# A change to a kernel

A Trainium2 kernel in raw Bass. Each change is traced through the code before it is run; then its result is given, and at the end why.

## The inputs

The reference program's inputs, by name, type and shape:

~~~text
L0_attn_x: float32 [4, 1024, 128]
L0_attn_W_qkv_v: float32 [32, 128]
L0_attn_W_qkv_u: float32 [384, 32]
L0_attn_W_o_v: float32 [32, 128]
L0_attn_W_o_u: float32 [128, 32]
L0_ffn_gate_w1: float32 [128, 128]
L0_ffn_gate_b1: float32 [128]
L0_ffn_gate_w2: float32 [8, 128]
L0_ffn_gate_b2: float32 [8]
L0_ffn_W1: float32 [512, 128]
L0_ffn_b1: float32 [512]
L0_ffn_W2: float32 [128, 512]
L0_ffn_b2: float32 [128]
L0_ffn_TW1: float32 [8, 512, 128]
L0_ffn_Tb1: float32 [8, 512]
L0_ffn_TW2: float32 [8, 128, 512]
L0_ffn_Tb2: float32 [8, 128]
L1_attn_Wq: float32 [128, 128]
L1_attn_Wk: float32 [128, 128]
L1_attn_Wv: float32 [128, 128]
L1_ffn_Wqkv: float32 [6, 128, 3072]
L1_ffn_q_scale: float32 [6, 64]
L1_ffn_k_scale: float32 [6, 64]
L1_ffn_Wo: float32 [6, 1024, 128]
L1_ffn_ln_g: float32 [6, 128]
L1_ffn_ln_b: float32 [6, 128]
L1_ffn_W1: float32 [6, 128, 682]
L1_ffn_b1: float32 [6, 682]
L1_ffn_W2: float32 [6, 341, 128]
L1_ffn_b2: float32 [6, 128]
~~~

## The kernel

This version passes the check below. Parts that the changes do not touch are left out, as marked.

~~~python
from contextlib import ExitStack
import concourse.bass as bass
import numpy as np
from concourse import mybir
F32 = mybir.dt.float32
BF16 = mybir.dt.bfloat16
ALU = mybir.AluOpType
ACT = mybir.ActivationFunctionType
AX_X = mybir.AxisListType.X
P = 128
BATCH, SEQ, DIM = 4, 1024, 128
TOKENS = BATCH * SEQ
TILES = TOKENS // P
TPB = SEQ // P
CH = 512
CHUNKS = TOKENS // CH
HEADS = 16
HD = DIM // HEADS
RANK = 32
FF, EXPERTS = 512, 8
DEPTH, DH, WIN = 6, 64, 32
# ... lines 22 to 29 left out
GH = 4
GROUPS = BATCH * HEADS // GH
SM_SCALE = 1.0 / float(np.sqrt(np.float32(HD)))
FIRST = 1
def ds(start, n):
    return bass.ds(start, n)
def semaphores(nc, ctx, tag):
# ... lines 37 to 40 left out
    def sem(name, start=FIRST):
        taken.append(nc.alloc_semaphore(f"{tag}_{name}"))
        if start:
            nc.sync.sem_inc(taken[-1], start)
        return taken[-1]
    ctx.callback(clear)
    return sem
def layer_norm_pe(nc, pe, stat, ones, resid, sq, ln, n):
    pe.wait_ge(ln["resid"], n + 1 + FIRST)
    nc.tensor.matmul(stat[:, 0, :], ones[:, :], resid[:, :], start=True, stop=True).then_inc(ln["mean"], 1)
    pe.wait_ge(ln["sq"], n + 1 + FIRST)
    nc.tensor.matmul(stat[:, 1, :], ones[:, :], sq[:, :], start=True, stop=True).then_inc(ln["var"], 1)
def layer_norm_act(nc, act, stat, sd, eps, ln, n):
    act.wait_ge(ln["var"], n + 1 + FIRST)
    act.wait_ge(ln["inv"], n + FIRST)
    nc.scalar.activation(sd[:, :], stat[:, 1, :], ACT.Sqrt, bias=eps[:, 0:1]).then_inc(ln["sd"], 1)
def layer_norm_dve(nc, dve, stat, resid, sq, sd, out, ln, n):
    dve.wait_ge(ln["mean"], n + 1 + FIRST)
    nc.vector.tensor_tensor(resid[:, :], resid[:, :], stat[:, 0, :], ALU.subtract).then_inc(ln["cent"], 1)
    dve.wait_ge(ln["cent"], n + 1 + FIRST)
    nc.vector.tensor_tensor(sq[:, :], resid[:, :], resid[:, :], ALU.mult).then_inc(ln["sq"], 1)
    dve.wait_ge(ln["sd"], n + 1 + FIRST)
    nc.vector.reciprocal(sd[:, :], sd[:, :]).then_inc(ln["inv"], 1)
    dve.wait_ge(ln["inv"], n + 1 + FIRST)
    nc.vector.tensor_tensor(out, resid[:, :], sd[:, :], ALU.mult).then_inc(ln["out"], 1)
def build(nc, A, out_dram):
    with ExitStack() as whole:
        def keep(name, shape, dt=F32):
            return whole.enter_context(nc.sbuf_tensor(name, shape, dt))
        XT = keep("XT", [P, TOKENS])
# ... lines 71 to 76 stand in the diff
        with ExitStack() as ctx:
            loaded = semaphores(nc, ctx, "s0")("loaded", 0)
            with nc.Block() as block:
                @block.sync
# ... lines 81 to 87 stand in the diff
                    nc.vector.memset(eps[:, :], EPS)
        with ExitStack() as ctx:
            vals = ctx.enter_context(nc.sbuf_tensor("a1_vals", [P, TILES, HEADS, HD + 1], F32))
# ... lines 91 to 107 stand in the diff
            return ctx.enter_context(nc.sbuf_tensor(f"{tag}p_{name}", shape, dt))
        sem = semaphores(nc, ctx, f"{tag}p")
        KD = RANK if low_rank else DIM
        wdown = sb("wdown", [DIM, RANK])
        w = sb("w", [KD, 3 * DIM])
        src = sb("src", [KD, CH])
        part = sb("part", [P, 2, 3, CH], BF16)
        rest = sb("rest", [P, 2, 2, CH])
        p_src = ctx.enter_context(nc.psum_tensor(f"{tag}p_psrc", [P, CH], F32))
        p_qk = ctx.enter_context(nc.psum_tensor(f"{tag}p_pqk", [P, 2, CH], F32))
        p_v = ctx.enter_context(nc.psum_tensor(f"{tag}p_pv", [P, 4, DIM], F32))
        weights, down, src_ready = sem("weights", 0), sem("down"), sem("src_ready")
        projected, first, rest1 = sem("projected"), sem("first"), sem("rest1")
        second, third, v_ready, v_kept = sem("second"), sem("third"), sem("v_ready"), sem("v_kept")
        stored = [sem("q_stored", 0), sem("k_stored", 0)]
        with nc.Block() as block:
            @block.sync
            def _(sp):
                if low_rank:
                    sp.dma_start(wdown[:, :], A["qkv_down"]).then_inc(weights, 16)
                    sp.dma_start(w[:, :], A["qkv_up"]).then_inc(weights, 16)
                else:
                    sp.dma_start(w[:, 0:DIM], A["wq"]).then_inc(weights, 16)
                    sp.dma_start(w[:, DIM:2 * DIM], A["wk"]).then_inc(weights, 16)
                    sp.dma_start(w[:, 2 * DIM:3 * DIM], A["wv"]).then_inc(weights, 16)
                for c in range(CHUNKS):
# ... lines 134 to 142 left out
            def _(pe):
                pe.wait_ge(weights, 32 if low_rank else 48)
                with pe.Fori(0, CHUNKS) as c:
# ... lines 146 to 155 left out
                    for t in range(4):
                        mm = nc.tensor.matmul(p_v[:, t, :], src[:, t * P:(t + 1) * P],
# ... lines 158 to 160 left out
            def _(act):
                with act.Fori(0, CHUNKS) as c:
                    if low_rank:
                        act.wait_ge(down, c + 1 + FIRST)
                        act.wait_ge(v_ready, c + FIRST)
                        nc.scalar.copy(src[:, :], p_src[0:RANK, :]).then_inc(src_ready, 1)
                    else:
                        act.wait_ge(v_ready, c + FIRST)
                        nc.scalar.copy(src[:, :], XT[:, ds(c * CH + X0, CH)]).then_inc(src_ready, 1)
                    act.wait_ge(v_ready, c + 1 + FIRST)
                    nc.scalar.copy(vals[:, ds(c * 4, 4), :, 0:HD],
                                   p_v[:, :, :].rearrange("p t (h d) -> p t h d", h=HEADS)).then_inc(v_kept, 1)
# ... lines 173 to 191 left out
def attention(nc, A, tag, vals, attn, q_parts, k_parts, ident, causal):
    PAIRED, BUFS = 2, 3
    with ExitStack() as ctx:
        def sb(name, shape, dt=F32):
            return ctx.enter_context(nc.sbuf_tensor(f"{tag}_{name}", shape, dt))
        sem = semaphores(nc, ctx, f"{tag}")
        QS = sb("QS", [P, BUFS, GH, SEQ], BF16)
        KS = sb("KS", [P, BUFS, GH, SEQ], BF16)
# ... lines 200 to 255 left out
        with nc.Block() as block:
# ... lines 257 to 273 left out
                def copy(g, b):
                    src = vals[:, ds(g // 4 * TPB, TPB), ds(g % 4 * GH, GH), :]
                    nc.gpsimd.tensor_copy(V[b][:, :, :, 0:HD + 1], src).then_inc(v_ready, 1)
# ... lines 277 to 359 left out
            def _(pe):
# ... lines 361 to 496 left out
                dst = turned(use)
                for t in range(4):
                    mm = nc.tensor.transpose(dst[:, t, :, :].rearrange("p h d -> p (h d)"),
# ... lines 500 to 502 left out
            def _(act):
# ... lines 504 to 510 left out
                def keep_out(u, before):
                    act.wait_ge(weighted, before + 1 + FIRST)
                    act.wait_ge(o_turned, u + 1 + FIRST)
                    nc.scalar.copy(osum[:, :], p_o[:, :]).then_inc(o_kept, 1)
                def step(s, g, b):
# ... lines 516 to 518 left out
                    for pair in range(PAIRED):
# ... lines 520 to 526 left out
                        nc.scalar.activation(probs[:, s % 2, 2 * pair:2 * pair + 2, c0:CH],
                                             p_s[:, pair, :, c0:CH], ACT.Exp,
                                             scale=SM_SCALE).then_inc(exped, 1)
                act.wait_ge(ones_set, 1 + FIRST)
                rows_of(0, 0)
                for s in range(NS):
                    step(s, 0, 0)
                with act.Fori(0, (GROUPS - 1) // BUFS) as i:
                    for b in range(BUFS):
                        for s in range(NS):
# ... lines 537 to 561 stand in the diff
                def _(sp):
                    sp.dma_start(wdown[:, :], A["o_down"]).then_inc(weights, 16)
# ... lines 564 to 725 stand in the diff
    PPB = SEQ // PAIR
    PAIRS = DEPTH * PPL
    BCOLS = SEQ + 1
    KCH = [(0, P), (P, 2 * P), (2 * P, DI)]
    QH = 4
    with ExitStack() as ctx:
        def sb(name, shape, dt=F32):
            return ctx.enter_context(nc.sbuf_tensor(f"w_{name}", shape, dt))
        sem = semaphores(nc, ctx, "w")
# ... lines 735 to 737 left out
        wo = sb("wo", [P, INNER // P, DIM])
        w1 = sb("w1", [P, 2 * DI])
        w2 = sb("w2", [P, 3, DIM])
        vecs = sb("vecs", [P, 10])
        scales = sb("scales", [P, DEPTH * 4])
        rot = sb("rot", [P, 4, SEQ])
# ... lines 744 to 746 left out
        center = sb("center", [P, P])
# ... lines 748 to 754 left out
        sq = sb("sq", [P, 8, 2, PAIR])
# ... lines 756 to 775 left out
        V = sb("V", [P, 2, INNER])
# ... lines 777 to 781 left out
        rs0 = sb("rs0", [P, PAIR])
        rsh = sb("rsh", [P, PAIR])
        gl = sb("gl", [P, 3, PAIR])
        hid = sb("hid", [P, 3, PAIR])
        p_a = ctx.enter_context(nc.psum_tensor("w_pa", [P, 4, CH], F32))
        p_r = [ctx.enter_context(nc.psum_tensor(f"w_pr{j}", [P, 2, PAIR], F32)) for j in range(3)]
        p_c = ctx.enter_context(nc.psum_tensor("w_pc", [P, 2, PAIR], F32))
        UNIT_BANK = (p_r[2], p_r[0], p_r[1], p_r[2], p_r[0], p_r[1], p_r[2], p_r[0])
        N2_BANK = p_r[1]
        T_BANK = p_r[2]
        F_BANK = (p_r[0], p_r[1], p_r[2])
        RK_BANK = (p_r[0], p_r[1], p_r[2], p_r[0])
# ... lines 794 to 817 left out
        with nc.Block() as block:
# ... lines 819 to 1077 left out
                def centre(m):
                    pe.wait_ge(S["x1"], m + 1 + FIRST)
                    nc.tensor.matmul(p_c[:, 1, :], center[:, :], x1[:, 0:PAIR], start=True,
                                     stop=True).then_inc(S["cx"], 1)
                def variance(m):
                    pe.wait_ge(S["xsq"], m + 1 + FIRST)
                    nc.tensor.matmul(p_c[:, 0, :], ones[:, :], xsq[:, :], start=True, stop=True).then_inc(S["var"], 1)
# ... lines 1085 to 1159 left out
                def square(u, m):
                    act.wait_ge(S[f"read{u}"], m + 1 + FIRST)
                    if u == 0:
                        act.wait_ge(S["n2"], m + FIRST)
                    nc.scalar.square(sq[:, u, :, :], UNIT_BANK[u][:, :, :]).then_inc(S[f"sq{u}"], 1)
# ... lines 1165 to 1193 left out
                def gelu(m):
                    nc.scalar.preload_act_table(ACT.Gelu)
                    act.wait_ge(S["vecs"], m // PPL * 16 + 16)
                    act.wait_ge(S["hid"], m + FIRST)
                    for k in range(3):
                        act.wait_ge(S["f1" if k == 2 else "f0"], m + 1 + FIRST)
                        n = KCH[k][1] - KCH[k][0]
                        op = nc.scalar.activation(gl[0:n, k, :], F_BANK[k // 2][0:n, k % 2, :], ACT.Gelu,
                                                  bias=vecs[0:n, 7 + k:8 + k])
                        if k:
                            op.then_inc(S[("gl01", "gl")[k - 1]], 1)
# ... lines 1205 to 1272 left out
            def _(dve):
# ... lines 1274 to 1414 left out
                def turn(n, attend, finish, late, early):
# ... lines 1416 to 1450 left out
                    if finish:
                        gate(n - 2)
                    if late:
                        scale_k(n)
                    if finish:
                        second_residual(n - 2)
                    if early:
                        for u in range(4):
                            products(u, n + 1)
                for u in range(4):
                    products(u, 0)
                turn(0, False, False, True, True)
                turn(1, True, False, True, True)
                with nc.Fori(0, PAIRS - 4, engines=bass.OrderedEngineSet([dve.engine]), hint_back_edge=True) as i:
                    turn(i + 2, True, True, True, True)
                turn(PAIRS - 2, True, True, True, True)
# ... lines 1467 to 1507 stand in the diff
    k, q = np.arange(P)[:, None], np.arange(P)[None, :]
    causal = np.stack([ident, np.where(q > k, f32(NEG), f32(0)), np.where(k > q, f32(NEG), f32(0))], 1).astype(f32)
    r = np.arange(P) % WIN
    c = np.arange(WIN)
    before = np.where(c[None, :] < r[:, None], f32(-1e30), f32(0))
    own = np.where(c[None, :] > r[:, None], f32(-1e30), f32(0))
    pairs = SEQ // (2 * P)
    wmask = np.zeros((P, pairs, 2, 4, 2, WIN), f32)
    wmask[:, :, :, :, 0] = before[:, None, None, None]
    wmask[:, :, :, :, 1] = own[:, None, None, None]
    wmask[0:WIN, 0, 0, :, 0] = f32(-1e30)
    wmask = wmask.reshape(P, 8, 2 * P)
    notfirst = np.ones((P, pairs), f32)
    notfirst[:, 0] = 0
    center = (ident - f32(1.0 / DIM)).astype(f32)
# ... lines 1523 to 1531 left out
    half = np.arange(0, DH, 2, dtype=f32)
    inv_freq = (f32(1.0) / f32(10000.0) ** (half / f32(DH))).astype(f32)
    t = np.arange(SEQ, dtype=f32)
    freqs = (t[:, None] * inv_freq[None, :]).astype(f32)
    base = ((half + f32(0.4 * DH)) / f32(1.4 * DH)).astype(f32)
    power = ((t - SEQ // 2) / f32(WIN // 2)).astype(f32)
    scale = (base[None, :] ** power[:, None]).astype(f32)
    cos, sin = np.cos(freqs).astype(f32), np.sin(freqs).astype(f32)
    inv = f32(1.0) / scale
# ... lines 1541 to 1571 left out
    experts = np.stack([ffn(i["L0_ffn_TW1"][e], i["L0_ffn_TW2"][e], i["L0_ffn_Tb1"][e], i["L0_ffn_Tb2"][e])
                        for e in range(EXPERTS)], 1)
# ... lines 1574 to 1598 left out
    A = {k[3:]: nc.dram_tensor(k, v.shape, mybir.dt.from_np(v.dtype), kind="ExternalInput").ap()
         for k, v in arrays.items()}
    out = nc.dram_tensor("out_dram", (DIM, TOKENS), F32, kind="ExternalOutput").ap()
# ... lines 1602 to 1604 left out
~~~

## The check

Each version is built for the chip and then run in the instruction-level simulator with its race detector on. The run must end, and the outputs must be finite and agree with the reference within bounds. A version can fail by a data race, a semaphore race, a deadlock, NaN or inf, wrong values, a read of memory that it has not written, or a refusal by the build. The simulator fills memory that was never written with NaN and refuses most reads of bytes that still belong to an earlier tile.

## Change 1, to the kernel above

~~~diff
--- before.py
+++ after.py
@@ -71,6 +71,7 @@
         X0 = 0
         ident = keep("ident", [P, P])
         ones = keep("ones", [P, P])
+        center = keep("center", [P, P])
         eps = keep("eps", [P, 1])
         q_parts = nc.dram_tensor("q_parts", [BATCH * P, PARTS, SEQ], BF16, kind="Internal").ap()
         k_parts = nc.dram_tensor("k_parts", [BATCH * P, PARTS, SEQ], BF16, kind="Internal").ap()
@@ -81,7 +82,8 @@
                 def _(sp):
                     sp.dma_start(XT[:, X0:X0 + TOKENS], A["x"]).then_inc(loaded, 16)
                     sp.dma_start(ident[:, :], A["c_ident"]).then_inc(loaded, 16)
-                    sp.wait_ge(loaded, 32)
+                    sp.dma_start(center[:, :], A["c_center"]).then_inc(loaded, 16)
+                    sp.wait_ge(loaded, 48)
                 @block.vector
                 def _(dve):
                     nc.vector.memset(ones[:, :], 1.0 / DIM)
@@ -91,17 +93,17 @@
             attn = ctx.enter_context(nc.sbuf_tensor("a1_attn", [P, TILES, DIM], F32))
             project(nc, A, "a1", XT, X0, vals, q_parts, k_parts, low_rank=True)
             attention(nc, A, "a1", vals, attn, q_parts, k_parts, ident, causal=False)
-            finish(nc, A, "a1", XT, X0, attn, ident, ones, eps, low_rank=True)
-        expert_ffn(nc, A, XT, X0, ones, eps)
+            finish(nc, A, "a1", XT, X0, attn, ident, center, ones, eps, low_rank=True)
+        expert_ffn(nc, A, XT, X0, center, ones, eps)
         with ExitStack() as ctx:
             vals = ctx.enter_context(nc.sbuf_tensor("a2_vals", [P, TILES, HEADS, HD + 1], F32))
             attn = ctx.enter_context(nc.sbuf_tensor("a2_attn", [P, TILES, DIM], F32))
             project(nc, A, "a2", XT, X0, vals, q_parts, k_parts, low_rank=False)
             attention(nc, A, "a2", vals, attn, q_parts, k_parts, ident, causal=True)
-            finish(nc, A, "a2", XT, X0, attn, ident, ones, eps, low_rank=False)
+            finish(nc, A, "a2", XT, X0, attn, ident, center, ones, eps, low_rank=False)
         XS = keep("XS", [P, BATCH * (SEQ + 1)])
         windowed(nc, A, XT, ident, ones, eps, XS)
-        last_norm(nc, XT, XS, ones, eps, out_dram)
+        last_norm(nc, XT, XS, center, ones, eps, out_dram)
 def project(nc, A, tag, XT, X0, vals, q_parts, k_parts, low_rank):
     with ExitStack() as ctx:
         def sb(name, shape, dt=F32):
@@ -537,25 +539,30 @@
                             step(s, i * BUFS + (b + 1), (b + 1) % BUFS)
                 keep_out(GROUPS * 2 - 1, GROUPS * NS)
                 act.wait_ge(m_stored, (GROUPS + 1) * 48)
-def finish(nc, A, tag, XT, X0, attn, ident, ones, eps, low_rank):
+def finish(nc, A, tag, XT, X0, attn, ident, center, ones, eps, low_rank):
     with ExitStack() as ctx:
         def sb(name, shape, dt=F32):
             return ctx.enter_context(nc.sbuf_tensor(f"{tag}f_{name}", shape, dt))
+        def ps(name, shape):
+            return ctx.enter_context(nc.psum_tensor(f"{tag}f_{name}", shape, F32))
         sem = semaphores(nc, ctx, f"{tag}f")
-        stage = sb("stage", [P, CH])
-        turned = sb("turned", [P, CH])
-        low = sb("low", [RANK, CH])
+        turned = sb("turned", [P, 2, CH])
+        low = sb("low", [RANK, 2, CH])
         wdown = sb("wdown", [DIM, RANK])
         wup = sb("wup", [RANK, DIM])
-        resid, sq, sd = sb("resid", [P, CH]), sb("sq", [P, CH]), sb("sd", [P, CH])
-        p_t = ctx.enter_context(nc.psum_tensor(f"{tag}f_pt", [P, CH], F32))
-        p_low = ctx.enter_context(nc.psum_tensor(f"{tag}f_plow", [P, CH], F32))
-        p_y = ctx.enter_context(nc.psum_tensor(f"{tag}f_py", [P, CH], F32))
-        stat = ctx.enter_context(nc.psum_tensor(f"{tag}f_stat", [P, 2, CH], F32))
-        ln = {k: sem(f"ln_{k}") for k in ("resid", "mean", "sq", "var", "sd", "inv", "cent", "out")}
-        weights, staged, t_done, t_kept, low_done, low_kept, y_done = (
-            sem("weights", 0), sem("staged"), sem("t_done"), sem("t_kept"), sem("low_done"), sem("low_kept"),
-            sem("y_done"))
+        resid = sb("resid", [P, 2, CH])
+        sq = sb("sq", [P, 2, CH])
+        rs0 = sb("rs0", [P, 2, CH])
+        rsh = sb("rsh", [P, 2, CH])
+        p_t, p_low, p_y = ps("pt", [P, CH]), ps("plow", [P, CH]), ps("py", [P, CH])
+        p_c, p_v = ps("pc", [P, 2, CH]), ps("pv", [P, 2, CH])
+        weights = sem("weights", 0)
+        t_done, t_kept, low_done, low_kept, y_done = (
+            sem("t_done"), sem("t_kept"), sem("low_done"), sem("low_kept"), sem("y_done"))
+        centred, squared, varied, logged, rooted = (
+            sem("centred"), sem("squared"), sem("varied"), sem("logged"), sem("rooted"))
+        scaled, halved, times, placed, summed = sem("scaled"), sem("halved"), sem("times"), sem("placed"), sem("summed")
+        UP, CEN, VAR = (2, 3, 4) if low_rank else (0, 1, 2)
         with nc.Block() as block:
             if low_rank:
                 @block.sync
@@ -564,162 +571,312 @@
                     sp.dma_start(wup[:, :], A["o_up"]).then_inc(weights, 16)
             @block.tensor
             def _(pe):
+                def turn(c):
+                    pe.wait_ge(t_kept if low_rank else summed, c + FIRST)
+                    for t in range(4):
+                        mm = nc.tensor.transpose(p_t[:, t * P:(t + 1) * P], attn[:, c * 4 + t, :], ident[:, :])
+                    mm.then_inc(t_done, 1)
+                def down(c):
+                    pe.wait_ge(t_kept, c + 1 + FIRST)
+                    pe.wait_ge(low_kept, c + FIRST)
+                    nc.tensor.matmul(p_low[0:RANK, :], wdown[:, :], turned[:, c % 2, :], start=True,
+                                     stop=True).then_inc(low_done, 1)
+                def up(c):
+                    pe.wait_ge(low_kept, c + 1 + FIRST)
+                    pe.wait_ge(summed, c + FIRST)
+                    nc.tensor.matmul(p_y[:, :], wup[:, :], low[:, c % 2, :], start=True,
+                                     stop=True).then_inc(y_done, 1)
+                def centre(c):
+                    pe.wait_ge(summed, c + 1 + FIRST)
+                    if c >= 2:
+                        pe.wait_ge(times, c - 1 + FIRST)
+                    nc.tensor.matmul(p_c[:, c % 2, :], center[:, :], resid[:, c % 2, :], start=True,
+                                     stop=True).then_inc(centred, 1)
+                def variance(c):
+                    pe.wait_ge(squared, c + 1 + FIRST)
+                    if c >= 2:
+                        pe.wait_ge(scaled, c - 1 + FIRST)
+                    nc.tensor.matmul(p_v[:, c % 2, :], ones[:, :], sq[:, c % 2, :], start=True,
+                                     stop=True).then_inc(varied, 1)
                 if low_rank:
                     pe.wait_ge(weights, 32)
-                with pe.Fori(0, CHUNKS) as c:
-                    pe.wait_ge(staged, c + 1 + FIRST)
-                    pe.wait_ge(ln["resid"], c + FIRST)
-                    for t in range(4):
-                        mm = nc.tensor.transpose(p_t[:, t * P:(t + 1) * P], stage[:, t * P:(t + 1) * P],
-                                                 ident[:, :])
-                    mm.then_inc(t_done, 1)
+                for tick in range(CHUNKS + VAR):
+                    if tick - VAR >= 0:
+                        variance(tick - VAR)
+                    if 0 <= tick - CEN < CHUNKS:
+                        centre(tick - CEN)
                     if low_rank:
-                        pe.wait_ge(t_kept, c + 1 + FIRST)
-                        nc.tensor.matmul(p_low[0:RANK, :], wdown[:, :], turned[:, :], start=True,
-                                         stop=True).then_inc(low_done, 1)
-                        pe.wait_ge(low_kept, c + 1 + FIRST)
-                        nc.tensor.matmul(p_y[:, :], wup[:, :], low[:, :], start=True,
-                                         stop=True).then_inc(y_done, 1)
-                    layer_norm_pe(nc, pe, stat, ones, resid, sq, ln, c)
+                        if 0 <= tick - UP < CHUNKS:
+                            up(tick - UP)
+                        if 0 <= tick - 1 < CHUNKS:
+                            down(tick - 1)
+                    if tick < CHUNKS:
+                        turn(tick)
             @block.scalar
             def _(act):
-                with act.Fori(0, CHUNKS) as c:
+                nc.scalar.preload_act_table_set("natural_log_exp_and_others")
+                def keep_turned(c):
+                    act.wait_ge(t_done, c + 1 + FIRST)
+                    if c >= 2:
+                        act.wait_ge(low_done, c - 1 + FIRST)
+                    nc.scalar.copy(turned[:, c % 2, :], p_t[:, :]).then_inc(t_kept, 1)
+                def keep_low(c):
+                    act.wait_ge(low_done, c + 1 + FIRST)
+                    if c >= 2:
+                        act.wait_ge(y_done, c - 1 + FIRST)
+                    nc.scalar.copy(low[:, c % 2, :], p_low[0:RANK, :]).then_inc(low_kept, 1)
+                def square(c):
+                    act.wait_ge(centred, c + 1 + FIRST)
+                    if c >= 2:
+                        act.wait_ge(placed, c - 1 + FIRST)
+                    nc.scalar.square(sq[:, c % 2, :], p_c[:, c % 2, :]).then_inc(squared, 1)
+                def root(c):
+                    act.wait_ge(varied, c + 1 + FIRST)
+                    if c >= 2:
+                        act.wait_ge(placed, c - 1 + FIRST)
+                    nc.scalar.activation(rs0[:, c % 2, :], p_v[:, c % 2, :], ACT.Ln,
+                                         bias=eps[:, 0:1]).then_inc(logged, 1)
+                    act.wait_ge(logged, c + 1 + FIRST)
+                    nc.scalar.activation(rs0[:, c % 2, :], rs0[:, c % 2, :], ACT.Exp,
+                                         scale=-0.5).then_inc(rooted, 1)
+                for tick in range(CHUNKS + VAR):
+                    if tick - VAR >= 0:
+                        root(tick - VAR)
+                    if 0 <= tick - CEN < CHUNKS:
+                        square(tick - CEN)
                     if low_rank:
-                        act.wait_ge(t_done, c + 1 + FIRST)
-                        nc.scalar.copy(turned[:, :], p_t[:, :]).then_inc(t_kept, 1)
-                        act.wait_ge(low_done, c + 1 + FIRST)
-                        nc.scalar.copy(low[:, :], p_low[0:RANK, :]).then_inc(low_kept, 1)
-                    layer_norm_act(nc, act, stat, sd, eps, ln, c)
+                        if 0 <= tick - 1 < CHUNKS:
+                            keep_low(tick - 1)
+                        if tick < CHUNKS:
+                            keep_turned(tick)
             @block.vector
             def _(dve):
-                with dve.Fori(0, CHUNKS) as c:
-                    dve.wait_ge(t_done, c + FIRST)
-                    nc.vector.tensor_copy(stage[:, :],
-                                          attn[:, ds(c * 4, 4), :].rearrange("p t d -> p (t d)")).then_inc(staged, 1)
+                def add(c):
                     dve.wait_ge(y_done if low_rank else t_done, c + 1 + FIRST)
-                    dve.wait_ge(ln["out"], c + FIRST)
-                    x = XT[:, ds(c * CH + X0, CH)]
-                    nc.vector.tensor_tensor(resid[:, :], x, (p_y if low_rank else p_t)[:, :],
-                                            ALU.add).then_inc(ln["resid"], 1)
-                    layer_norm_dve(nc, dve, stat, resid, sq, sd, x, ln, c)
-def expert_ffn(nc, A, XT, X0, ones, eps):
+                    if c >= 2:
+                        dve.wait_ge(centred, c - 1 + FIRST)
+                    nc.vector.tensor_tensor(resid[:, c % 2, :], XT[:, X0 + c * CH:X0 + (c + 1) * CH],
+                                            (p_y if low_rank else p_t)[:, :], ALU.add).then_inc(summed, 1)
+                def normalise(c):
+                    dve.wait_ge(rooted, c + 1 + FIRST)
+                    nc.vector.scalar_tensor_tensor(rsh[:, c % 2, :], p_v[:, c % 2, :], eps[:, 0:1], rs0[:, c % 2, :],
+                                                   ALU.add, ALU.mult).then_inc(scaled, 1)
+                    dve.wait_ge(squared, c + 1 + FIRST)
+                    nc.vector.tensor_tensor(sq[:, c % 2, :], p_c[:, c % 2, :], rs0[:, c % 2, :],
+                                            ALU.mult).then_inc(times, 1)
+                    dve.wait_ge(scaled, c + 1 + FIRST)
+                    nc.vector.scalar_tensor_tensor(rsh[:, c % 2, :], rsh[:, c % 2, :], -0.5, rs0[:, c % 2, :],
+                                                   ALU.mult, ALU.mult).then_inc(halved, 1)
+                    dve.wait_ge(times, c + 1 + FIRST)
+                    dve.wait_ge(halved, c + 1 + FIRST)
+                    nc.vector.scalar_tensor_tensor(XT[:, X0 + c * CH:X0 + (c + 1) * CH], rsh[:, c % 2, :], 1.5,
+                                                   sq[:, c % 2, :], ALU.add, ALU.mult).then_inc(placed, 1)
+                for tick in range(CHUNKS + VAR):
+                    if 0 <= tick - UP < CHUNKS:
+                        add(tick - UP)
+                    if tick - VAR >= 0:
+                        normalise(tick - VAR)
+def expert_ffn(nc, A, XT, X0, center, ones, eps):
     WC = 2 * FF + FF // P + 1
     B1, B2 = 2 * FF, 2 * FF + FF // P
+    HALVES = 2 * BATCH
     with ExitStack() as ctx:
         def sb(name, shape, dt=F32):
             return ctx.enter_context(nc.sbuf_tensor(f"ffn_{name}", shape, dt))
         sem = semaphores(nc, ctx, "ffn")
         base = sb("base", [P, WC])
         experts = sb("experts", [P, EXPERTS, WC])
-        merged = sb("merged", [P, WC])
+        merged = sb("merged", [P, 2, WC])
         gw1 = sb("gw1", [P, DIM])
         gb1 = sb("gb1", [P, 1])
         gw2 = sb("gw2", [P, EXPERTS])
         gb2 = sb("gb2", [P, EXPERTS])
-        xb = sb("xb", [P, SEQ])
         hid = sb("hid", [P, CH])
-        hsum = sb("hsum", [P, 2])
-        hmean = sb("hmean", [P, P])
-        htot = sb("htot", [P, 1])
-        gate = sb("gate", [P, EXPERTS])
-        u = sb("u", [P, 4, CH])
-        resid, sq, sd = sb("resid", [P, CH]), sb("sq", [P, CH]), sb("sd", [P, CH])
-        p_h = ctx.enter_context(nc.psum_tensor("ffn_ph", [P, CH], F32))
-        p_g = ctx.enter_context(nc.psum_tensor("ffn_pg", [P, CH], F32))
+        hsum = sb("hsum", [P, BATCH, 2])
+        hmean = sb("hmean", [P, BATCH, P])
+        htot = sb("htot", [P, BATCH])
+        gate = sb("gate", [P, BATCH, EXPERTS])
+        u = sb("u", [P, 2, 4, CH])
+        resid = sb("resid", [P, 2, CH])
+        sq = sb("sq", [P, 2, CH])
+        rs0 = sb("rs0", [P, 2, CH])
+        rsh = sb("rsh", [P, 2, CH])
         p_u = ctx.enter_context(nc.psum_tensor("ffn_pu", [P, 2, CH], F32))
-        p_y = ctx.enter_context(nc.psum_tensor("ffn_py", [P, CH], F32))
-        stat = ctx.enter_context(nc.psum_tensor("ffn_stat", [P, 2, CH], F32))
-        ln = {k: sem(f"ln_{k}") for k in ("resid", "mean", "sq", "var", "sd", "inv", "cent", "out")}
-        weights, x_in, h_done, h_sum, h_tot, h_mean, g_done, gated, merged_s = (
-            sem("weights", 0), sem("x_in"), sem("h_done"), sem("h_sum"), sem("h_tot"), sem("h_mean"),
-            sem("g_done"), sem("gated"), sem("merged"))
+        p_y = ctx.enter_context(nc.psum_tensor("ffn_py", [P, 2, CH], F32))
+        p_c = ctx.enter_context(nc.psum_tensor("ffn_pc", [P, 2, CH], F32))
+        p_v = ctx.enter_context(nc.psum_tensor("ffn_pv", [P, 2, CH], F32))
+        weights, expert_in = sem("weights", 0), sem("expert_in", 0)
+        h_done, h_sum, h_tot, h_mean, g_done, gated, merged_s = (
+            sem("h_done"), sem("h_sum"), sem("h_tot"), sem("h_mean"), sem("g_done"), sem("gated"), sem("merged"))
         u_done, u_kept, y_done = sem("u_done"), sem("u_kept"), sem("y_done")
+        summed, centred, squared, varied, logged, rooted = (
+            sem("summed"), sem("centred"), sem("squared"), sem("varied"), sem("logged"), sem("rooted"))
+        scaled, halved, times, placed = sem("scaled"), sem("halved"), sem("times"), sem("placed")
+        def x_of(q):
+            return XT[:, X0 + q * CH:X0 + (q + 1) * CH]
         with nc.Block() as block:
             @block.sync
             def _(sp):
-                for dst, name in ((gw1, "gate_w1"), (gb1, "gate_b1"), (gw2, "gate_w2"), (gb2, "gate_b2"),
-                                  (base, "ffn_base")):
+                for dst, name in ((gw1, "gate_w1"), (gb1, "gate_b1"), (gw2, "gate_w2"), (gb2, "gate_b2")):
                     sp.dma_start(dst[:, :], A[name]).then_inc(weights, 16)
-                sp.dma_start(experts[:, :, :], A["ffn_experts"]).then_inc(weights, 16)
+                sp.dma_start(base[:, :], A["ffn_base"]).then_inc(expert_in, 16)
+                sp.dma_start(experts[:, :, :], A["ffn_experts"]).then_inc(expert_in, 16)
             @block.tensor
             def _(pe):
-                pe.wait_ge(weights, 96)
-                with pe.Fori(0, BATCH) as b:
-                    for half in range(2):
-                        if half:
-                            pe.wait_ge(h_sum, b * 2 + 1 + FIRST)
-                        else:
-                            pe.wait_ge(h_sum, b * 2 + FIRST)
-                            pe.wait_ge(x_in, b + 1 + FIRST)
-                        nc.tensor.matmul(p_h[:, :], gw1[:, :], xb[:, half * CH:(half + 1) * CH],
-                                         start=True, stop=True).then_inc(h_done, 1)
+                def up(q):
+                    b = q // 2
+                    if q % 2 == 0:
+                        pe.wait_ge(merged_s, (b + 1) * EXPERTS + FIRST)
+                    for f in range(4):
+                        n = q * 4 + f
+                        if n >= 2:
+                            pe.wait_ge(u_kept, n - 1 + FIRST)
+                        nc.tensor.matmul(p_u[:, f % 2, :], merged[:, b % 2, f * P:(f + 1) * P], x_of(q),
+                                         start=True, stop=True).then_inc(u_done, 1)
+                def down(q):
+                    b = q // 2
+                    pe.wait_ge(u_kept, q * 4 + 4 + FIRST)
+                    if q >= 2:
+                        pe.wait_ge(summed, q - 1 + FIRST)
+                    for f in range(4):
+                        mm = nc.tensor.matmul(p_y[:, q % 2, :], merged[:, b % 2, FF + f * P:FF + (f + 1) * P],
+                                              u[:, q % 2, f, :], start=f == 0, stop=f == 3)
+                    mm.then_inc(y_done, 1)
+                def centre(q):
+                    pe.wait_ge(summed, q + 1 + FIRST)
+                    if q >= 2:
+                        pe.wait_ge(times, q - 1 + FIRST)
+                    nc.tensor.matmul(p_c[:, q % 2, :], center[:, :], resid[:, q % 2, :], start=True,
+                                     stop=True).then_inc(centred, 1)
+                def variance(q):
+                    pe.wait_ge(squared, q + 1 + FIRST)
+                    if q >= 2:
+                        pe.wait_ge(scaled, q - 1 + FIRST)
+                    nc.tensor.matmul(p_v[:, q % 2, :], ones[:, :], sq[:, q % 2, :], start=True,
+                                     stop=True).then_inc(varied, 1)
+                pe.wait_ge(weights, 64)
+                for q in range(HALVES):
+                    if q >= 2:
+                        pe.wait_ge(h_sum, q - 1 + FIRST)
+                    nc.tensor.matmul(p_u[:, q % 2, :], gw1[:, :], x_of(q), start=True, stop=True).then_inc(h_done, 1)
+                for b in range(BATCH):
                     pe.wait_ge(h_mean, b + 1 + FIRST)
-                    nc.tensor.matmul(p_g[:, 0:EXPERTS], hmean[:, :], gw2[:, :], start=True,
-                                     stop=True).then_inc(g_done, 1)
-                    pe.wait_ge(merged_s, b * (EXPERTS + 0) + EXPERTS + FIRST)
-                    for half in range(2):
-                        for f in range(4):
-                            back = half * 4 + f - 1
-                            if back >= 0:
-                                pe.wait_ge(u_kept, b * 8 + back + FIRST)
-                            else:
-                                pe.wait_ge(u_kept, b * 8 + FIRST)
-                            nc.tensor.matmul(p_u[:, f % 2, :], merged[:, f * P:(f + 1) * P],
-                                             xb[:, half * CH:(half + 1) * CH], start=True,
-                                             stop=True).then_inc(u_done, 1)
-                        pe.wait_ge(u_kept, b * 8 + (half * 4 + 4) + FIRST)
-                        pe.wait_ge(ln["resid"], b * 2 + half + FIRST)
-                        for f in range(4):
-                            mm = nc.tensor.matmul(p_y[:, :], merged[:, FF + f * P:FF + (f + 1) * P],
-                                                  u[:, f, :], start=f == 0, stop=f == 3)
-                        mm.then_inc(y_done, 1)
-                        layer_norm_pe(nc, pe, stat, ones, resid, sq, ln, b * 2 + half)
+                    nc.tensor.matmul(p_y[:, b % 2, b // 2 * EXPERTS:(b // 2 + 1) * EXPERTS], hmean[:, b, :], gw2[:, :],
+                                     start=True, stop=True).then_inc(g_done, 1)
+                pe.wait_ge(gated, BATCH + FIRST)
+                for b in range(BATCH + 1):
+                    if b < BATCH:
+                        up(2 * b)
+                        up(2 * b + 1)
+                    if b:
+                        variance(2 * b - 2)
+                        variance(2 * b - 1)
+                    if b < BATCH:
+                        down(2 * b)
+                        down(2 * b + 1)
+                        centre(2 * b)
+                        centre(2 * b + 1)
             @block.scalar
             def _(act):
-                act.wait_ge(weights, 96)
-                with act.Fori(0, BATCH) as b:
-                    for half in range(2):
-                        act.wait_ge(h_done, b * 2 + (half + 1) + FIRST)
-                        act.wait_ge(h_tot, b + FIRST)
-                        act.wait_ge(h_sum, b * 2 + half + FIRST)
-                        nc.scalar.activation(hid[:, :], p_h[:, :], ACT.Relu, bias=gb1[:, 0:1],
-                                             accum_out=hsum[:, half:half + 1]).then_inc(h_sum, 1)
-                    for half in range(2):
-                        for f in range(4):
-                            act.wait_ge(u_done, b * 8 + (half * 4 + f + 1) + FIRST)
-                            act.wait_ge(y_done, b * 2 + half + FIRST)
-                            nc.scalar.activation(u[:, f, :], p_u[:, f % 2, :], ACT.Gelu_apprx_tanh,
-                                                 bias=merged[:, B1 + f:B1 + f + 1]).then_inc(u_kept, 1)
-                        layer_norm_act(nc, act, stat, sd, eps, ln, b * 2 + half)
+                def gelu(q):
+                    b = q // 2
+                    for f in range(4):
+                        act.wait_ge(u_done, q * 4 + f + 1 + FIRST)
+                        if q >= 2 and f == 0:
+                            act.wait_ge(y_done, q - 1 + FIRST)
+                        nc.scalar.activation(u[:, q % 2, f, :], p_u[:, f % 2, :], ACT.Gelu_apprx_tanh,
+                                             bias=merged[:, b % 2, B1 + f:B1 + f + 1]).then_inc(u_kept, 1)
+                def square(q):
+                    act.wait_ge(centred, q + 1 + FIRST)
+                    if q >= 2:
+                        act.wait_ge(placed, q - 1 + FIRST)
+                    nc.scalar.square(sq[:, q % 2, :], p_c[:, q % 2, :]).then_inc(squared, 1)
+                def root(q):
+                    act.wait_ge(varied, q + 1 + FIRST)
+                    if q >= 2:
+                        act.wait_ge(placed, q - 1 + FIRST)
+                    nc.scalar.activation(rs0[:, q % 2, :], p_v[:, q % 2, :], ACT.Ln,
+                                         bias=eps[:, 0:1]).then_inc(logged, 1)
+                    act.wait_ge(logged, q + 1 + FIRST)
+                    nc.scalar.activation(rs0[:, q % 2, :], rs0[:, q % 2, :], ACT.Exp,
+                                         scale=-0.5).then_inc(rooted, 1)
+                act.wait_ge(weights, 64)
+                for q in range(HALVES):
+                    act.wait_ge(h_done, q + 1 + FIRST)
+                    if q:
+                        act.wait_ge(h_sum, q + FIRST)
+                    nc.scalar.activation(hid[:, :], p_u[:, q % 2, :], ACT.Relu, bias=gb1[:, 0:1],
+                                         accum_out=hsum[:, q // 2, q % 2:q % 2 + 1]).then_inc(h_sum, 1)
+                for b in range(BATCH + 1):
+                    if b < BATCH:
+                        nc.scalar.preload_act_table(ACT.Gelu_apprx_tanh)
+                        gelu(2 * b)
+                        gelu(2 * b + 1)
+                    if b:
+                        nc.scalar.preload_act_table_set("natural_log_exp_and_others")
+                        root(2 * b - 2)
+                        root(2 * b - 1)
+                    if b < BATCH:
+                        square(2 * b)
+                        square(2 * b + 1)
             @block.vector
             def _(dve):
-                dve.wait_ge(weights, 96)
-                with dve.Fori(0, BATCH) as b:
-                    dve.wait_ge(u_done, b * 8 + FIRST)
-                    nc.vector.tensor_copy(xb[:, :], XT[:, ds(b * SEQ + X0, SEQ)]).then_inc(x_in, 1)
-                    dve.wait_ge(h_sum, b * 2 + 2 + FIRST)
-                    nc.vector.reduce_sum(htot[:, :], hsum[:, :], AX_X).then_inc(h_tot, 1)
-                    dve.wait_ge(h_tot, b + 1 + FIRST)
-                    nc.vector.tensor_scalar(hmean[:, :], ones[:, :], htot[:, 0:1], float(DIM) / SEQ, ALU.mult,
-                                            ALU.mult).then_inc(h_mean, 1)
-                    dve.wait_ge(g_done, b + 1 + FIRST)
-                    nc.vector.tensor_tensor(gate[:, :], p_g[:, 0:EXPERTS], gb2[:, :], ALU.add).then_inc(gated, 1)
-                    dve.wait_ge(gated, b + 1 + FIRST)
-                    dve.wait_ge(ln["out"], b * 2 + FIRST)
+                def merge(b):
+                    if b >= 2:
+                        dve.wait_ge(y_done, 2 * b - 2 + FIRST)
+                        dve.wait_ge(summed, 2 * b - 2 + FIRST)
                     for e in range(EXPERTS):
                         if e:
                             dve.wait_ge(merged_s, b * EXPERTS + e + FIRST)
                         nc.vector.scalar_tensor_tensor(
-                            merged[:, :], experts[:, e, :], gate[:, e:e + 1],
-                            (base if e == 0 else merged)[:, :], ALU.mult, ALU.add).then_inc(merged_s, 1)
-                    for half in range(2):
-                        dve.wait_ge(y_done, b * 2 + (half + 1) + FIRST)
-                        dve.wait_ge(ln["out"], b * 2 + half + FIRST)
-                        nc.vector.scalar_tensor_tensor(
-                            resid[:, :], p_y[:, :], merged[:, B2:B2 + 1], xb[:, half * CH:(half + 1) * CH],
-                            ALU.add, ALU.add).then_inc(ln["resid"], 1)
-                        layer_norm_dve(nc, dve, stat, resid, sq, sd, XT[:, ds(b * SEQ + (X0 + half * CH), CH)],
-                                       ln, b * 2 + half)
+                            merged[:, b % 2, :], experts[:, e, :], gate[:, b, e:e + 1],
+                            base[:, :] if e == 0 else merged[:, b % 2, :], ALU.mult, ALU.add).then_inc(merged_s, 1)
+                def add(q):
+                    b = q // 2
+                    dve.wait_ge(y_done, q + 1 + FIRST)
+                    if q >= 2:
+                        dve.wait_ge(centred, q - 1 + FIRST)
+                    nc.vector.scalar_tensor_tensor(
+                        resid[:, q % 2, :], p_y[:, q % 2, :], merged[:, b % 2, B2:B2 + 1], x_of(q),
+                        ALU.add, ALU.add).then_inc(summed, 1)
+                def normalise(q):
+                    dve.wait_ge(rooted, q + 1 + FIRST)
+                    nc.vector.scalar_tensor_tensor(rsh[:, q % 2, :], p_v[:, q % 2, :], eps[:, 0:1], rs0[:, q % 2, :],
+                                                   ALU.add, ALU.mult).then_inc(scaled, 1)
+                    dve.wait_ge(squared, q + 1 + FIRST)
+                    nc.vector.tensor_tensor(sq[:, q % 2, :], p_c[:, q % 2, :], rs0[:, q % 2, :],
+                                            ALU.mult).then_inc(times, 1)
+                    dve.wait_ge(scaled, q + 1 + FIRST)
+                    nc.vector.scalar_tensor_tensor(rsh[:, q % 2, :], rsh[:, q % 2, :], -0.5, rs0[:, q % 2, :],
+                                                   ALU.mult, ALU.mult).then_inc(halved, 1)
+                    dve.wait_ge(times, q + 1 + FIRST)
+                    dve.wait_ge(halved, q + 1 + FIRST)
+                    nc.vector.scalar_tensor_tensor(x_of(q), rsh[:, q % 2, :], 1.5,
+                                                   sq[:, q % 2, :], ALU.add, ALU.mult).then_inc(placed, 1)
+                dve.wait_ge(weights, 64)
+                for b in range(BATCH):
+                    dve.wait_ge(h_sum, 2 * b + 2 + FIRST)
+                    nc.vector.reduce_sum(htot[:, b:b + 1], hsum[:, b, :], AX_X).then_inc(h_tot, 1)
+                    dve.wait_ge(h_tot, b + 1 + FIRST)
+                    nc.vector.tensor_scalar(hmean[:, b, :], ones[:, :], htot[:, b:b + 1], float(DIM) / SEQ, ALU.mult,
+                                            ALU.mult).then_inc(h_mean, 1)
+                for b in range(BATCH):
+                    dve.wait_ge(g_done, BATCH + FIRST)
+                    nc.vector.tensor_tensor(gate[:, b, :], p_y[:, b % 2, b // 2 * EXPERTS:(b // 2 + 1) * EXPERTS],
+                                            gb2[:, :], ALU.add).then_inc(gated, 1)
+                dve.wait_ge(gated, BATCH + FIRST)
+                dve.wait_ge(expert_in, 32)
+                merge(0)
+                merge(1)
+                for b in range(BATCH + 1):
+                    if b:
+                        normalise(2 * b - 2)
+                        normalise(2 * b - 1)
+                    if b < BATCH:
+                        add(2 * b)
+                        add(2 * b + 1)
+                    if b + 2 < BATCH:
+                        merge(b + 2)
 def windowed(nc, A, XT, ident, ones, eps, XS):
     PAIR = 2 * P
     PPL = TOKENS // PAIR
@@ -1467,41 +1624,97 @@
                 turn(PAIRS - 1, True, True, True, False)
                 turn(PAIRS, True, True, False, False)
                 turn(PAIRS + 1, False, True, False, False)
-def last_norm(nc, XT, XS, ones, eps, out_dram):
+def last_norm(nc, XT, XS, center, ones, eps, out_dram):
     with ExitStack() as ctx:
         def sb(name, shape, dt=F32):
             return ctx.enter_context(nc.sbuf_tensor(f"last_{name}", shape, dt))
         sem = semaphores(nc, ctx, "last")
-        resid, sq, sd = sb("resid", [P, CH]), sb("sq", [P, CH]), sb("sd", [P, CH])
-        stat = ctx.enter_context(nc.psum_tensor("last_stat", [P, 2, CH], F32))
-        ln = {k: sem(f"ln_{k}") for k in ("resid", "mean", "sq", "var", "sd", "inv", "cent", "out")}
+        resid = sb("resid", [P, 2, CH])
+        sq = sb("sq", [P, 2, CH])
+        rs0 = sb("rs0", [P, 2, CH])
+        rsh = sb("rsh", [P, 2, CH])
+        p_c = ctx.enter_context(nc.psum_tensor("last_pc", [P, 2, CH], F32))
+        p_v = ctx.enter_context(nc.psum_tensor("last_pv", [P, 2, CH], F32))
+        summed, centred, squared, varied, logged, rooted = (
+            sem("summed"), sem("centred"), sem("squared"), sem("varied"), sem("logged"), sem("rooted"))
+        scaled, halved, times, placed = sem("scaled"), sem("halved"), sem("times"), sem("placed")
         stored = sem("stored", 0)
         with nc.Block() as block:
             @block.sync
             def _(sp):
                 for c in range(CHUNKS):
-                    sp.wait_ge(ln["out"], c + 1 + FIRST)
+                    sp.wait_ge(placed, c + 1 + FIRST)
                     sp.dma_start(out_dram[:, c * CH:(c + 1) * CH],
                                  XT[:, c * CH:(c + 1) * CH]).then_inc(stored, 16)
                 sp.wait_ge(stored, CHUNKS * 16)
+            @block.gpsimd
+            def _(pool):
+                for c in range(CHUNKS):
+                    if c >= 2:
+                        pool.wait_ge(centred, c - 1 + FIRST)
+                    lo = c * CH + c // 2
+                    nc.gpsimd.tensor_tensor(resid[0:64, c % 2, :], XS[0:64, lo:lo + CH],
+                                            XT[0:64, c * CH:(c + 1) * CH], ALU.add)
+                    nc.gpsimd.tensor_tensor(resid[64:128, c % 2, :], XS[64:128, lo + 1:lo + 1 + CH],
+                                            XT[64:128, c * CH:(c + 1) * CH], ALU.add).then_inc(summed, 1)
             @block.tensor
             def _(pe):
-                with pe.Fori(0, CHUNKS) as c:
-                    layer_norm_pe(nc, pe, stat, ones, resid, sq, ln, c)
+                def centre(c):
+                    pe.wait_ge(summed, c + 1 + FIRST)
+                    if c >= 2:
+                        pe.wait_ge(times, c - 1 + FIRST)
+                    nc.tensor.matmul(p_c[:, c % 2, :], center[:, :], resid[:, c % 2, :], start=True,
+                                     stop=True).then_inc(centred, 1)
+                def variance(c):
+                    pe.wait_ge(squared, c + 1 + FIRST)
+                    if c >= 2:
+                        pe.wait_ge(scaled, c - 1 + FIRST)
+                    nc.tensor.matmul(p_v[:, c % 2, :], ones[:, :], sq[:, c % 2, :], start=True,
+                                     stop=True).then_inc(varied, 1)
+                for tick in range(CHUNKS + 1):
+                    if tick:
+                        variance(tick - 1)
+                    if tick < CHUNKS:
+                        centre(tick)
             @block.scalar
             def _(act):
-                with act.Fori(0, CHUNKS) as c:
-                    layer_norm_act(nc, act, stat, sd, eps, ln, c)
+                def square(c):
+                    act.wait_ge(centred, c + 1 + FIRST)
+                    if c >= 2:
+                        act.wait_ge(placed, c - 1 + FIRST)
+                    nc.scalar.square(sq[:, c % 2, :], p_c[:, c % 2, :]).then_inc(squared, 1)
+                def root(c):
+                    act.wait_ge(varied, c + 1 + FIRST)
+                    if c >= 2:
+                        act.wait_ge(placed, c - 1 + FIRST)
+                    nc.scalar.activation(rs0[:, c % 2, :], p_v[:, c % 2, :], ACT.Ln,
+                                         bias=eps[:, 0:1]).then_inc(logged, 1)
+                    act.wait_ge(logged, c + 1 + FIRST)
+                    nc.scalar.activation(rs0[:, c % 2, :], rs0[:, c % 2, :], ACT.Exp,
+                                         scale=-0.5).then_inc(rooted, 1)
+                for tick in range(CHUNKS + 1):
+                    if tick < CHUNKS:
+                        square(tick)
+                    if tick:
+                        root(tick - 1)
             @block.vector
             def _(dve):
-                with dve.Fori(0, CHUNKS) as c:
-                    dve.wait_ge(ln["out"], c + FIRST)
-                    lo = c * CH + c // 2
-                    nc.vector.tensor_tensor(resid[0:64, :], XS[0:64, ds(lo, CH)],
-                                            XT[0:64, ds(c * CH, CH)], ALU.add)
-                    nc.vector.tensor_tensor(resid[64:128, :], XS[64:128, ds(lo + 1, CH)],
-                                            XT[64:128, ds(c * CH, CH)], ALU.add).then_inc(ln["resid"], 1)
-                    layer_norm_dve(nc, dve, stat, resid, sq, sd, XT[:, ds(c * CH, CH)], ln, c)
+                def normalise(c):
+                    dve.wait_ge(rooted, c + 1 + FIRST)
+                    nc.vector.scalar_tensor_tensor(rsh[:, c % 2, :], p_v[:, c % 2, :], eps[:, 0:1], rs0[:, c % 2, :],
+                                                   ALU.add, ALU.mult).then_inc(scaled, 1)
+                    dve.wait_ge(squared, c + 1 + FIRST)
+                    nc.vector.tensor_tensor(sq[:, c % 2, :], p_c[:, c % 2, :], rs0[:, c % 2, :],
+                                            ALU.mult).then_inc(times, 1)
+                    dve.wait_ge(scaled, c + 1 + FIRST)
+                    nc.vector.scalar_tensor_tensor(rsh[:, c % 2, :], rsh[:, c % 2, :], -0.5, rs0[:, c % 2, :],
+                                                   ALU.mult, ALU.mult).then_inc(halved, 1)
+                    dve.wait_ge(times, c + 1 + FIRST)
+                    dve.wait_ge(halved, c + 1 + FIRST)
+                    nc.vector.scalar_tensor_tensor(XT[:, c * CH:(c + 1) * CH], rsh[:, c % 2, :], 1.5,
+                                                   sq[:, c % 2, :], ALU.add, ALU.mult).then_inc(placed, 1)
+                for c in range(CHUNKS):
+                    normalise(c)
 def shape_constants():
     f32 = np.float32
     ident = np.eye(P, dtype=f32)
~~~

### Trace

1. Hunks in order:
   - `build`: persistent `center` [P,P] (512 B per partition), a third DMA on `loaded`, wait 32 to 48, new arguments.
   - `finish`: two-slot `turned`, `low`, `resid`, `sq`, `rs0`, `rsh`; PSUM `p_t`, `p_low`, `p_y`, `p_c`, `p_v`; loops become unrolled ticks; the norm uses Ln/Exp plus a correction.
   - `expert_ffn`: `xb` removed, `merged` and `u` doubled, gates computed up front in `p_y`, new `expert_in`.
   - `last_norm`: the sum moves to gpsimd, the norm is pipelined, and the store waits on `placed`.

2. Who writes `center`? The sync DMA does, and `sp.wait_ge(loaded, 48)` equals 3 x 16 before that block ends. `shape_constants` forms `ident - 1/DIM`, which is symmetric, so `centre` gives x minus its mean. The line that names it `c_center` is left out. The windowed buffer is `w_center`, a different name.

3. PSUM: `finish` has 1+1+1+2+2 = 7 banks. `expert_ffn` has 2+2+2+2 = 8 of 8, and each [P,2,CH] slot is exactly one 2 KiB bank. `last_norm` has 4. SBUF in `windowed` grows by only 512 B for `center`; its total cannot be formed.

4. `finish`, low rank, UP=2, CEN=3, VAR=4. Tick 0: PE `turn(0)`, ACT `keep_turned(0)`. Tick 1: PE `down(0)`, `turn(1)`; ACT `keep_low(0)`. Tick 2: `up(0)` needs `low_kept` 2, given in ACT tick 1; DVE `add(0)`. Tick 3: `centre(0)` needs `summed` 2; ACT `square(0)`. Tick 4: `variance(0)`, ACT `root(0)`, DVE `add(2)` and then `normalise(0)`. `add(2)` needs `up(2)` from PE tick 4, which waits `low_kept` 4 from ACT tick 3. Tick 5: `centre(2)` waits `times` 2 and `square(2)` waits `placed` 2, both from DVE tick 4. No cycle. The last tick, 11, has `variance(7)`, `root(7)`, `normalise(7)`.

5. `finish`, full rank: UP=0, CEN=1, VAR=2. `turn(c)` waits `summed` c+1, so `add(c-1)` has read the single `p_t`. Tick 3: `centre(2)` waits `times` 2 from DVE tick 2, where `add(2)` needs only `turn(2)` and `centred` 2. This moves forward.

6. Can a slot be overwritten early? For c=2: `keep_turned` waits `low_done` 2, so `down(0)` has read slot 0. `keep_low` waits `y_done` 2. `add` waits `centred` 2. `square` and `root` wait `placed` 2, so the last DVE readers of `sq` and `rs0` are done. `rsh` is rewritten only after `rooted` 4, behind `root(2)` and therefore behind `placed` 2. Every reuse is covered. Single-buffered `p_y` waits `summed` c+1 and `p_low` waits `low_kept` c+1.

7. Do ACT and DVE meet in one bank? `root` reads `p_v[c%2]`; `normalise` reads it only after `rooted`. `square` reads `p_c[c%2]`; `tensor_tensor` reads it after `squared`. PE rewrites them after `scaled` and `times`. DVE overwrites `sq[c%2]` after `rooted`, behind `varied`, so PE has read it. Same-engine read-after-write, which the Trainium skill's VectorE page says needs a semaphore, is guarded by the waits on `scaled`, `halved`, `times` and `logged`.

8. Values: y = exp(-0.5 ln(v+eps)). `rsh` = (v+eps)y, then times -0.5 y, then (rsh + 1.5) times (centred times y). This is one Newton step for the reciprocal root. The `ones` matrix of 1/DIM gives the variance. Each instruction has at most one PSUM tensor input.

9. `expert_ffn` start: four DMAs give `weights` 64; `expert_in` reaches 32 from two and DVE waits 32 before merging. The q=2 hidden matmul waits `h_sum` 2, so ACT has read bank 0. q=7 waits 7, so q=5 is done. `hid` reuse waits on the previous `h_sum`. `htot` and `hmean` have columns or slots per batch.

10. Do gate matmuls destroy each other? b=0 and b=2 use bank 0 columns 0-7 and 8-15; b=1 and b=3 use bank 1. Each starts its group. The Trainium skill's PSUM page says the clear removes bits and leaves data, and nothing accumulates later in these groups. DVE waits `g_done` 5 before any read, so PE is not in the bank. PE waits `gated` 5 before `down(0)` can overwrite it.

11. `expert_ffn` main part: `up(0)` needs `merged_s` 9, behind all `h_sum`, so the hidden reads of `p_u` are finished. n=2 waits `u_kept` 2; n=31 waits 31, meaning 30 kept. `gelu(2)` waits `y_done` 2 before reusing u slot 0. `down(2)` waits `summed` 2. `merge(2)` waits `y_done` 5 and `summed` 5? The code gives `2*2-2+FIRST` = 3, two completions, exactly q=0 and q=1, which are the users of merged slot 0. The figure 5 was wrong. ACT's bias reads are behind `u_kept`, which `down` awaited.

12. Cycle test: PE b=1 is up2, up3, var0, var1, down2, down3, centre2, centre3. ACT is gelu2, gelu3, root0, root1, square2, square3. DVE after add0, add1, merge2 runs normalise0, normalise1, add2, add3, merge3. `up(3)` proceeds with `gelu`; `variance(0)` has `squared`; `centre(2)` needs `add(2)`, which needs `down(2)`. `square(2)` needs `placed` 2. `up(4)` needs `merged_s` 25 from merge2, already issued. The last trip, b=4, has variance, root and normalise of 6 and 7. It drains.

13. `x_of(q)` is read in place: `placed(q)` writes it after `add(q)`, behind `y_done`, so `up(q)` has read it, and the hidden pass finished earlier. No stale batch data enters.

14. `last_norm`: only the second gpsimd add increments `summed`. Does that cover partitions 0-63? The skill's GPSIMD page warns that cores are not mutually ordered, but each core finishes its share of N before N+1, and completion joins all eight cores, idle ones included. The second add reads nothing the first wrote. So `summed` also covers the first add. XS ends for c=7 at 3587+1+512 = 4100 = 4 x 1025. Operands are SBUF fp32, legal for gpsimd.

15. `last_norm` order: ACT tick 2 does `square(2)` before `root(1)`. `square(2)` needs `placed` 2 from `normalise(0)`, whose `root(0)` was tick 1, and `centred` 4 from `centre(2)`, needing `times` 2 from the same place. Chunk 7 ends with `variance(7)`, `root(7)`. The store waits `placed` c+2, after the XT write. Pool's resid reuse waits `centred`.

16. ACT tables: Ln and Exp share the preloaded set, and Gelu is preloaded again before each batch. The skill says a compiler pass inserts missing loads.

17. No fault found. The riskiest new access is the PE read of `resid[0:64]` from the unsignalled pool add, closed by the second add's `.then_inc(summed, 1)`. Residual risk is the detector's view of that pair and unseen space in `windowed`. The forecast is a pass.

Verdict before the run: it passes the check (chance of passing: 83 in 100).

### Result

The version failed with a semaphore race.

~~~text
SemaphoreRace: PE (I-14884) waits for semaphore $100 last_summed >= 2, which can be met by SP (I-14827) (incremented it to 1), Pool (I-14860) (incremented it to 2) and also by Pool (I-14860) (incremented it to 2), Pool (I-14862) (incremented it to 3): on hardware the wait may pass after either.
~~~

## Trying a fix

The message says that PE's wait for `last_summed` >= 2 counts SP's start value and Pool I-14860. Pool I-14862 is ready as well and may stand in for it. These are `.then_inc(summed, 1)` of chunks 0 and 1. Only `c >= 2` brings a Pool wait, so nothing orders chunk 1's increment after `centre(0)`'s wait; Pool queue order does not join the Q7 cores. The change set this off by moving the sum to `block.gpsimd`. The add on `resid[0:64]` also has no signal of its own. One repair for this wait is to signal both adds and hold each chunk until the previous pair has completed. Waiting in Pool on `summed` does this without a new semaphore; `centre` must then count two per chunk.

~~~diff
--- before.py
+++ after.py
@@ -1653,7 +1653,9 @@
                     if c >= 2:
                         pool.wait_ge(centred, c - 1 + FIRST)
+                    if c:
+                        pool.wait_ge(summed, 2 * c + FIRST)
                     lo = c * CH + c // 2
                     nc.gpsimd.tensor_tensor(resid[0:64, c % 2, :], XS[0:64, lo:lo + CH],
-                                            XT[0:64, c * CH:(c + 1) * CH], ALU.add)
+                                            XT[0:64, c * CH:(c + 1) * CH], ALU.add).then_inc(summed, 1)
                     nc.gpsimd.tensor_tensor(resid[64:128, c % 2, :], XS[64:128, lo + 1:lo + 1 + CH],
                                             XT[64:128, c * CH:(c + 1) * CH], ALU.add).then_inc(summed, 1)
@@ -1661,5 +1663,5 @@
             def _(pe):
                 def centre(c):
-                    pe.wait_ge(summed, c + 1 + FIRST)
+                    pe.wait_ge(summed, 2 * c + 2 + FIRST)
                     if c >= 2:
                         pe.wait_ge(times, c - 1 + FIRST)
~~~

`centre(0)` now waits for 3: SP's one and both adds of chunk 0. Chunk 1's adds start only after Pool has seen that same 3, so they cannot fill the count. Chunk 7 ends at 17, which is what `centre(7)` asks for. Pool waits only on its own earlier adds and on `centred`, so no cycle appears. The remaining risk is a second fault later in `last_norm` that the first one hid. Chance of passing: 88 in 100.

The patched version failed with a semaphore race.

~~~text
SemaphoreRace: PE (I-14897) increments semaphore 103:last_varied from 2 to 3 and is not ordered after Activation (I-14941)'s wait for it >= 2, which can be met by SP (I-14830) (incremented it to 1) and also by this update: on hardware the wait may pass after either.
~~~

### A second try, on top of the first

The first message is gone, but its cause was incomplete: its second way to reach 2 was Pool's two increments without SP's. Here `root(0)` on Activation needs 2, from PE's `variance(0)` and SP's start value (I-14830). PE I-14897, `variance(1)`, can stand in for SP's. ACT issues `square(1)` before `root(0)`, so that increment is not ordered after the wait; nor is it ordered after the start value, since `last_norm` takes nothing from SP first. A repair can put every increment behind the start values. `placed` is the last that SP raises, so Pool waits for it; `centre`, `square` and `normalise` follow through counted waits. `expert_ffn` and the low-rank `finish` wait for SP's DMAs, and the full-rank `turn` waits on `summed`, created last. One line in Pool therefore suffices.

~~~diff
--- before.py
+++ after.py
@@ -1650,4 +1650,5 @@
             @block.gpsimd
             def _(pool):
+                pool.wait_ge(placed, FIRST)
                 for c in range(CHUNKS):
                     if c >= 2:
~~~

SP raises all ten start values in order, with `placed` last, so Pool's first add follows them all. PE's first increment needs both adds of chunk 0, ACT's needs PE's and DVE's needs ACT's, so no later increment can replace a start value. DVE's first increment of `placed` is ordered after Pool's new wait through the same chain, and no cycle is added because SP raises `placed` before the block. A further hidden fault is the remaining risk. Chance of passing: 90 in 100.

The patched version passed the check.

The run confirms that the check accepts both tries' lines together; the patched version was not run on a chip. The wait on `placed` cures the fault. Try 1 blamed Q7 ordering and "may stand in for it", meaning I-14860; that Pool increment is in both printed ways, and I-14862 stood in for SP's increment. Neither message asks for a signal on both adds. The second try's "takes nothing from SP first" is too wide: with try 1 in place, Pool's wait in chunk 1 already counted SP's start of `summed`, but not the later start of `varied`. Its `if c:` wait likely adds order beyond need, giving up Pool's overlap of neighbouring chunks. Neither that wait nor the first add's own increment was tested alone.

## Why change 1 failed

The rule comes from the messages and the settled reading of such waits: an increment that a wait does not count but that could stand in for one that it counts must be ordered after the wait or after all the increments that it does count, and the start value from `nc.sync.sem_inc(taken[-1], start)` is one of those. Before the change `dve.wait_ge(ln["out"], c + FIRST)` opened the loop; "out" was created last, so DVE's first increment, and through it the other engines', stood behind every start.

By the code, a chip would likely take no harm. Each way to meet a reported wait still contains the increment that marks the data: chunk 0's second add, or `variance(0)`. Both adds of a chunk run on the same cores, counted from the operand's start partition, and the Trainium skill's GPSIMD page has a core begin an instruction only after its share of the one before. A late SP increment only makes the printed waits stricter.

The trace in hindsight. Steps 14 and 15 missed it. Step 14 asked whether "the second add" covers partitions 0-63, and step 15 ended at "Pool's resid reuse waits `centred`". Neither asked who brings a semaphore to 1, nor what orders that with the first increments that follow. The printed helper shows SP doing it, and `if c >= 2:` shows Pool starting with no wait. The trace never listed the waits that left with the removed loop.

Step 17 ranked the unsignalled first add as the main risk, while both messages concern the starting count. The first try took the same road, through the order of the Q7 cores, and its run showed the start still open at `last_varied`. The patched version closes it with one wait. Step 14's data argument agrees with the skill page; the counts in steps 11, 12 and 15 hold.

To carry over. When a stage's semaphores begin with an increment from SP, check after a rewrite that each increment which a wait does not count is ordered after that wait or after all that it counts, SP's start included. One way is that the engine which increments first waits for the last of those starting increments, or for something SP issues after them, and the other engines follow it. A threshold that counts the start may otherwise be met by later increments of the stage, which the checker refuses even if the data is ready.
